# A change to a kernel

A Trainium2 kernel in raw Bass. Each change is traced through the code before it is run; then its result is given, and at the end why.

## The inputs

The reference program's inputs, by name, type and shape:

~~~text
L0_attn_embeddings: float32 [8, 256, 128]
L0_attn_Wq: float32 [16, 128, 8]
L0_attn_bq: float32 [16, 8]
L0_attn_Wk: float32 [16, 128, 8]
L0_attn_bk: float32 [16, 8]
L0_attn_Wv: float32 [16, 128, 8]
L0_attn_bv: float32 [16, 8]
L0_attn_Wo: float32 [128, 128]
L0_attn_bo: float32 [128]
L0_ffn_Wr: float32 [8, 128]
L0_ffn_br: float32 [8]
L0_ffn_W1: float32 [8, 512, 128]
L0_ffn_b1: float32 [8, 512]
L0_ffn_W2: float32 [8, 128, 512]
L0_ffn_b2: float32 [8, 128]
L0_ffn_gamma: float32 [128]
L0_ffn_beta: float32 [128]
L1_attn_miu_x: float32 [1, 1, 128]
L1_attn_lambda_: float32 [5, 1, 1, 128]
L1_attn_A_lora: float32 [128, 160]
L1_attn_B_lora: float32 [5, 32, 128]
L1_attn_td_miu: float32 [1, 1, 128]
L1_attn_td_A: float32 [128, 64]
L1_attn_td_B: float32 [64, 128]
L1_attn_u: float32 [2, 64]
L1_attn_Wr: float32 [128, 128]
L1_attn_Wk: float32 [128, 128]
L1_attn_Wv: float32 [128, 128]
L1_attn_Wg: float32 [128, 128]
L1_attn_Wo: float32 [128, 128]
L1_attn_gn_gamma: float32 [128]
L1_attn_gn_beta: float32 [128]
L1_ffn_theta: float32 [128, 128]
L1_ffn_phi: float32 [128, 128]
L1_ffn_theta_noise: float32 [128, 128]
L1_ffn_phi_noise: float32 [128, 128]
L2_attn_ln_gamma: float32 [128]
L2_attn_ln_beta: float32 [128]
L2_attn_w_qkv: float32 [128, 384]
L2_attn_b_qkv: float32 [384]
L2_attn_w_out: float32 [128, 128]
L2_attn_b_out: float32 [128]
L2_ffn_Wqkv: float32 [6, 128, 3072]
L2_ffn_q_scale: float32 [6, 64]
L2_ffn_k_scale: float32 [6, 64]
L2_ffn_Wo: float32 [6, 1024, 128]
L2_ffn_ln_g: float32 [6, 128]
L2_ffn_ln_b: float32 [6, 128]
L2_ffn_W1: float32 [6, 128, 682]
L2_ffn_b1: float32 [6, 682]
L2_ffn_W2: float32 [6, 341, 128]
L2_ffn_b2: float32 [6, 128]
L3_attn_Wqkv: float32 [128, 384]
L3_attn_Wout: float32 [128, 128]
L3_attn_bout: float32 [128]
L3_ffn_gate_kernel: float32 [128, 8]
L3_ffn_w0_kernel: float32 [8, 128, 256]
L3_ffn_w1_kernel: float32 [8, 128, 256]
L3_ffn_wo_kernel: float32 [8, 256, 128]
~~~

## The kernel

This version passes the check below. Parts that the changes do not touch are left out, as marked.

~~~python
from contextlib import ExitStack
import numpy as np
import concourse.bass as bass
from concourse import mybir
ALU = mybir.AluOpType
ACT = mybir.ActivationFunctionType
AX = mybir.AxisListType
F32 = mybir.dt.float32
BF16 = mybir.dt.bfloat16
U32 = mybir.dt.uint32
P = 128
D = 128
B, SEQ = 8, 256
TILES = B * SEQ // P
HALVES = SEQ // P
HEADS, DK = 16, 8
EPS = 1e-5
MASKED = -1e30
LARGEST = 3.4028234e38
class Signals:
# ... lines 21 to 23 left out
        self.per = per
# ... lines 25 to 27 left out
    def __call__(self, name, step, k=0):
        return self.sems[name], step * self.per[name] + (self.base[name] + k)
    def use(self, per):
        assert set(per) <= set(self.sems)
        self.per = per
# ... lines 33 to 45 left out
        self.eng, self.signals, self.name, self.step, self.n = eng, signals, name, step, 0
# ... lines 47 to 56 left out
class Chip:
    def __init__(self, nc, ctx, dram, loop_names):
# ... lines 59 to 65 left out
        self.minus_half = ctx.enter_context(nc.sbuf_tensor("minus_half", [P, 1], F32))
NORM_SIGNALS = dict(norm_chain=1, moments=1, var=1, rstd=1, xn=1, xT_psum=1, xT=1)
class Norm:
    def __init__(self, chip, ctx, tiles, turned=True):
        self.tiles = tiles
        sb = lambda name, shape: ctx.enter_context(chip.nc.sbuf_tensor(chip.tag + "norm_" + name, shape, F32))
        self.stats = sb("stats", [P, tiles, 6])
        self.moments = sb("moments", [P, tiles, 2])
        self.var = sb("var", [P, tiles])
        self.rstd = sb("rstd", [P, tiles])
# ... lines 76 to 80 left out
def norm_vector(nc, dve, sig, m, step, source, target, used, which="", settled=()):
    T = m.tiles
# ... lines 83 to 90 left out
    nc.vector.tensor_scalar(m.var[:, :], m.moments[:, :, 1], EPS, None, ALU.add).then_inc(sig["var" + which], 1)
    dve.wait_ge(*sig("rstd" + which, step, 1))
    for name in used:
        dve.wait_ge(*sig(name, step))
    for wait in settled:
# ... lines 96 to 100 left out
def norm_rstd(nc, pool, sig, chip, m, step, which=""):
    pool.wait_ge(*sig("var" + which, step, 1))
    nc.gpsimd.tensor_tensor(m.rstd[:, :], m.var[:, :], chip.minus_half[:, :].to_broadcast([P, m.tiles]), ALU.pow)\
      .then_inc(sig["rstd" + which], 1)
# ... lines 105 to 123 left out
def enter(chip, cossin):
    nc = chip.nc
    with ExitStack() as ctx:
        sb = lambda name, shape: ctx.enter_context(nc.sbuf_tensor("angle_" + name, shape, F32))
        parts, angle, turns = sb("parts", [P, 4, D]), sb("sum", [P, 2, D]), sb("turns", [P, 2, D])
        sig = chip.once
        sig.use(dict(loaded=64, chain=10, reduced=1, set=2, entered=16 * (L1_GROUPS + 1)))
# ... lines 131 to 135 left out
        def _(pool):
            chip.loop.seed(pool)
            nc.gpsimd.memset(chip.minus_half[:, :], -0.5).then_inc(sig["set"], 1)
# ... lines 139 to 170 left out
def stage_l1_ffn(chip, cossin):
    nc, sig = chip.nc, chip.loop
    sig.use(L1_FFN_SIGNALS)
    T = TILES // L1_GROUPS
    with ExitStack() as ctx:
# ... lines 176 to 184 left out
        def _(dve):
            def statistics(step):
# ... lines 187 to 194 left out
                nc.vector.tensor_scalar(norm.var[:, of(step)], norm.moments[:, of(step), 1], EPS, None, ALU.add).then_inc(sig["var"], 1)
            def normalize(step):
                dve.wait_ge(*sig("rstd", step, 1))
# ... lines 198 to 246 left out
        def _(pool):
            for step in range(L1_GROUPS):
                pool.wait_ge(*sig("var", step, 1))
                nc.gpsimd.tensor_tensor(norm.rstd[:, of(step)], norm.var[:, of(step)], chip.minus_half[:, :].to_broadcast([P, T]), ALU.pow)\
                  .then_inc(sig["rstd"], 1)
# ... lines 252 to 274 left out
EXPERTS = 8
TOKEN_TILES = 4
LOADS = 4
def moe_signals(gated, chunks):
    per = dict(NORM_SIGNALS, logits=1, routed=1, top=1, gap=1, exp_gap=1, h_psum=EXPERTS * chunks,
               hidden=EXPERTS * chunks, o_psum=EXPERTS, mixed=EXPERTS, x=1 if gated else 2, route_chain=10)
    if gated:
        per.update(silu=EXPERTS * chunks)
    else:
        per.update(rwT_psum=1, rwT=1, bias_psum=1, based=1, moments2=1, var2=1, rstd2=1, out_chain=3)
    return per
def stage_moe(chip, level):
    nc, T = chip.nc, TOKEN_TILES
    sig, loaded = chip.loop, chip.once
# ... lines 289 to 296 left out
    with ExitStack() as ctx:
# ... lines 298 to 306 left out
        if not gated:
            b_gate, b_up, b_down = sb("b_gate", [P, EXPERTS]), sb("b_up", [P, EXPERTS, chunks]), sb("b_down", [EXPERTS, D])
            gamma, beta = sb("gamma", [P, D]), sb("beta", [P, D])
# ... lines 310 to 415 left out
        def _(act):
# ... lines 417 to 422 left out
            def exp_gap(step):
                act.wait_ge(*sig("gap", step, 1))
                nc.scalar.activation(weights[:, :, 1:2], gap[:, :, :], ACT.Exp).then_inc(sig["exp_gap"], 1)
# ... lines 426 to 458 left out
        def _(pool):
            def deviation(step):
                pool.wait_ge(*sig("var", step, 1))
                nc.gpsimd.tensor_tensor(norm.rstd[:, of(step)], norm.var[:, of(step)], chip.minus_half[:, :].to_broadcast([P, T]), ALU.pow)\
                  .then_inc(sig["rstd"], 1)
# ... lines 464 to 473 left out
        def _(dve):
            def statistics(step):
                first = of(step).start
# ... lines 477 to 484 left out
                nc.vector.tensor_scalar(norm.var[:, of(step)], norm.moments[:, of(step), 1], EPS, None, ALU.add).then_inc(sig["var"], 1)
            def normalize(step):
                dve.wait_ge(*sig("rstd", step, 1))
# ... lines 488 to 491 left out
                first = of(step).start
# ... lines 493 to 569 left out
            def finish_mix(step, out):
# ... lines 571 to 575 left out
                out(nc.vector.tensor_tensor(mix, mix, gamma[:, :].rearrange("p (a d) -> p a d", a=1).to_broadcast(row), ALU.mult))
                nc.vector.tensor_tensor(mix, mix, beta[:, :].rearrange("p (a d) -> p a d", a=1).to_broadcast(row), ALU.add).then_inc(sig["x"], 1)
# ... lines 578 to 622 left out
def moe_loads(level):
    small = 2 if level == 3 else 7
    return dict(loaded=16 * small, **{f"experts{n}": 16 * (3 if level == 3 else 2) for n in range(LOADS)})
# ... lines 626 to 631 left out
def joined(a, prefix, parts):
    columns = []
    for name, width in parts:
        v = a.pop(prefix + name) if prefix + name in a else a[name]
        v = np.asarray(v, np.float32).reshape(v.shape[0], width)
        columns.append(np.concatenate([v, np.zeros((P - v.shape[0], width), np.float32)]))
    return np.concatenate(columns, axis=1)
GROUPS, BAND = 4, 32
PAIRS = HEADS // 2
ROOM = 3
_every = [("wq", D), ("wk", D), ("wv", D), ("heads_of", GROUPS)]
_softmax = [("bq", GROUPS), ("bk", GROUPS), ("aug_of", GROUPS), ("bv", D)]
_last = [("bo", D), ("wo", D)]
ATTN_PARTS = {0: _every + _softmax + _last, 2: [("gamma", 1), ("beta", 1)] + _every + _softmax + _last,
              3: _every + [("wq_swap", D), ("wk_swap", D), ("rope", 2 * SEQ)] + _last}
def attention_signals(level):
    per = dict(norm_chain=1, moments=1, var=1, rstd=1, xn=1, based=1, xT_psum=1, xT=1, proj=1, v_psum=1, v=1,
               first_scores=GROUPS, scores=PAIRS, probs=PAIRS, pvT=GROUPS, ctxr=2, ctx_psum=2, ctx_chain=2,
               context=2, ctxT_psum=1, ctxT=1, out_psum=1, x=1)
    if level == 3:
        per.update(flat=1, rope=1, rope_chain=2, k_heads=2, den_probs=GROUPS, den=GROUPS)
    else:
        per.update(heads=2, negmax=GROUPS, negmaxT=1, q_aug=2)
    if level == 2:
        per.update(norm_chain_a=1, moments_a=1, var_a=1, rstd_a=1, xn_a=1, residual=1)
    return per
def stage_attention(chip, level):
    nc, sig, once = chip.nc, chip.loop, chip.once
    causal, softmax = level != 2, level != 3
    cut = causal and softmax
    scale = float(DK) ** -0.5
    dram = chip.dram
    T = HALVES
    sig.use(attention_signals(level))
    once.use(dict(loaded=32, set=3 if softmax else 1))
    drained = "negmax" if softmax else "den_probs"
    with ExitStack() as ctx:
        sb = lambda name, shape, dt=F32: ctx.enter_context(nc.sbuf_tensor(chip.tag + name, shape, dt))
        ps = lambda name, shape: ctx.enter_context(nc.psum_tensor(chip.tag + name, shape, F32))
        pack = sb("pack", [P, sum(width for _, width in ATTN_PARTS[level])])
        tiles = views(pack, ATTN_PARTS[level])
        if not softmax:
            tiles["rope"] = tiles["rope"].rearrange("p (n s) -> p n s", n=2)
# ... lines 675 to 687 left out
        else:
            flat, k_heads, turned = sb("flat", [P, ROOM, 4, SEQ]), sb("k_heads", [P, ROOM, 2, GROUPS, SEQ]), sb("turned", [P, 2, 2, SEQ])
        v = sb("v", [P, ROOM, T, HEADS, BAND])
        negmax = sb("negmax", [P, T, P]) if softmax else None
        den_exp, den = (None, None) if softmax else (sb("den_exp", [P, 2, GROUPS, T, SEQ]), sb("den", [P, 3, T, HEADS]))
        probs = sb("probs", [P, HEADS, T * SEQ - (P if causal else 0)])
        ctxr = sb("ctxr", [P, 2, 2 * SEQ])
        rden, context, ctxT = sb("rden", [P, 2, 2 * T, GROUPS, 1]), sb("context", [P, T, GROUPS, GROUPS, DK]), sb("ctxT", [P, SEQ])
        quad = ps("quad", [P, GROUPS, T * SEQ])
        duo = ps("duo", [P, 2, T * SEQ])
        pvT = ps("pvT", [P, 2, SEQ])
        turn = ps("turn", [P, 4 * P])
        tokens2 = lambda bank: bank[:, 0:SEQ].rearrange("p (t d) -> p t d", t=T)
        kinds2 = lambda bank: bank.rearrange("p (n s) -> p n s", n=2)
        runs = lambda step: 0 <= step < B
# ... lines 703 to 710 left out
        def _(pe):
            def turn_free(*before):
                for name, step, count in before:
                    if runs(step) and name in sig.per:
                        pe.wait_ge(*sig(name, step, count))
                        return
            def duo_free(*before):
                for name, step, count in before:
                    if runs(step) and name in sig.per:
# ... lines 720 to 740 left out
            def first_score(step, g):
# ... lines 742 to 746 left out
                if cut:
                    for j in range(GROUPS):
                        nc.tensor.matmul(kinds2(quad[:, j, :])[:, :, 0:P], ident_bf[:, :],
                                         mask[:, :].rearrange("p (o s) -> p o s", o=1).to_broadcast([P, T, P]),
                                         start=True, stop=False, skip_group_check=True)
                for t in range(T):
                    for j in range(GROUPS):
                        band = slice(BAND * j, BAND * (j + 1))
                        if softmax:
                            query, key = q_heads[band, step % ROOM, g, :], k_heads[band, step % ROOM, g, :]
                        else:
                            query, key = flat[band, step % ROOM, 0, :], k_heads[band, step % ROOM, 0, g, :]
                        if cut:
                            ins = nc.tensor.matmul(quad[:, j, t * P:(2 * t + 1) * P], query[:, t * P:(t + 1) * P],
                                                   key[:, 0:(t + 1) * P], start=False, stop=True, skip_group_check=True)
                        else:
                            ins = nc.tensor.matmul(quad[:, j, t * SEQ:(t + 1) * SEQ], query[:, t * P:(t + 1) * P], key,
                                                   start=True, stop=True, skip_group_check=True)
# ... lines 765 to 771 left out
                ins.then_inc(sig["negmaxT"], 1)
            def score(step, n):
                if softmax and n % 4 == 0:
                    pe.wait_ge(*sig("q_aug", step, n // 4 + 1))
                elif n == 0:
                    pe.wait_ge(*sig("k_heads", step, 2))
                g, heads = n // 2, (2 * (n % 2), 2 * (n % 2) + 1)
                if causal:
                    for side in range(2):
                        nc.tensor.matmul(kinds2(duo[:, side, :])[:, :, 0:P], ident_bf[:, :],
                                         maskT[:, :].rearrange("p (o s) -> p o s", o=1).to_broadcast([P, T, P]),
                                         start=True, stop=False, skip_group_check=True)
                for t in range(T):
                    for side, j in enumerate(heads):
                        band = slice(BAND * j, BAND * (j + 1))
                        if softmax:
                            query, key = q_aug[band, step % ROOM, g, :], k_heads[band, step % ROOM, g, :]
                        else:
                            query, key = flat[band, step % ROOM, 2, :], k_heads[band, step % ROOM, 1, g, :]
                        first = t * P if causal else 0
                        ins = nc.tensor.matmul(duo[:, side, t * SEQ:(t + 1) * SEQ - first], key[:, t * P:(t + 1) * P],
                                               query[:, first:SEQ], start=not causal, stop=True, skip_group_check=True)
                ins.then_inc(sig["scores"], 1)
            def weigh(step, g):
                if step == 0 and g == 0:
                    pe.wait_ge(*once("set", 1))
                if g == 0:
                    pe.wait_ge(*sig("v", step, 1))
                    pe.wait_ge(*sig("ctxr", step))
                elif g == 2:
                    pe.wait_ge(*sig("ctxr", step, 1))
                pe.wait_ge(*sig("probs", step, 2 * g + 2))
                for t in range(T):
                    first = t * P if causal else 0
                    for j in range(GROUPS):
                        ins = nc.tensor.matmul(pvT[BAND * j:BAND * (j + 1), g % 2, first:SEQ], v[:, step % ROOM, t, GROUPS * g + j, :],
                                               probs[:, GROUPS * g + j, t * SEQ:(t + 1) * SEQ - first], start=t == 0, stop=t == T - 1,
                                               skip_group_check=True)
                ins.then_inc(sig["pvT"], 1)
# ... lines 811 to 828 left out
            def body(s):
# ... lines 830 to 834 left out
                if runs(s - 1):
                    duo_free(("probs", s - 1, 1))
# ... lines 837 to 842 left out
                if runs(s - 1):
                    duo_free(("probs", s - 1, 2))
# ... lines 845 to 848 left out
                if runs(s - 1):
                    duo_free(("probs", s - 1, 3))
                    score(s - 1, 3)
                if runs(s + 1):
                    duo_free(("probs", s - 1, 4), ("probs", s - 1, 3), ("probs", s - 1, 2), ("probs", s - 1, 1), ("probs", s - 2, 8), ("probs", s - 2, 7), ("probs", s - 2, 6), ("probs", s - 2, 5), ("rope", s, 1), ("heads", s, 2), ("probs", s - 2, 4), ("probs", s - 2, 3), ("probs", s - 2, 2), ("probs", s - 2, 1), ("probs", s - 3, 8), ("probs", s - 3, 7), ("probs", s - 3, 6), ("probs", s - 3, 5))
# ... lines 854 to 864 left out
                if runs(s - 1):
                    duo_free(("rope", s + 1, 1), ("heads", s + 1, 2), ("probs", s - 1, 4))
# ... lines 867 to 869 left out
                if runs(s - 1):
                    duo_free(("probs", s - 1, 5))
# ... lines 872 to 877 left out
                if runs(s - 1):
                    duo_free(("probs", s - 1, 6))
# ... lines 880 to 885 left out
                if runs(s - 1):
                    duo_free(("probs", s - 1, 7))
# ... lines 888 to 890 left out
                if runs(s):
                    duo_free(("probs", s - 1, 8), ("probs", s - 1, 7), ("probs", s - 1, 6), ("probs", s - 1, 5), ("rope", s + 1, 1), ("heads", s + 1, 2))
# ... lines 893 to 896 left out
        def _(act):
            def copy_xT(step):
# ... lines 899 to 903 left out
                if level == 2:
                    ins = nc.scalar.activation(xT[:, :], turn[:, 0:SEQ], ACT.Identity, bias=tiles["beta"][:, 0:1],
                                               scale=tiles["gamma"][:, 0:1])
# ... lines 907 to 909 left out
            def read_projection(step, half):
# ... lines 911 to 914 left out
                if softmax:
                    for g in (2 * half, 2 * half + 1):
                        for n, (to, bias) in enumerate(((q_heads, tiles["bq"]), (k_heads, tiles["bk"]))):
                            ins = nc.scalar.activation(to[:, step % ROOM, g, :], duo[:, 0, n * SEQ:(n + 1) * SEQ], ACT.Identity,
                                                       bias=bias[:, g:g + 1], scale=heads_of[:, g:g + 1])
# ... lines 920 to 928 left out
            def exponential(step, n):
# ... lines 930 to 933 left out
                nc.scalar.activation(to, duo[:, :, 0:T * SEQ - (P if causal else 0)], ACT.Exp, scale=scale).then_inc(sig["probs"], 1)
# ... lines 935 to 983 left out
        def _(pool):
            def power(m, step, which):
                pool.wait_ge(*sig("var" + which, step, 1))
                nc.gpsimd.tensor_tensor(m.rstd[:, of(step)], m.var[:, of(step)], chip.minus_half[:, :].to_broadcast([P, T]), ALU.pow)\
                  .then_inc(sig["rstd" + which], 1)
# ... lines 989 to 992 left out
            def add_bias(step):
# ... lines 994 to 1000 left out
                nc.gpsimd.tensor_tensor(xs, xs, bo[:, :].rearrange("p (a d) -> p a d", a=1).to_broadcast([P, T, D]), ALU.add)\
                  .then_inc(sig["based"], 1)
            def only_heads(step, kind):
# ... lines 1004 to 1006 left out
                keys = flat[:, step % ROOM, 2 * kind + 1:2 * kind + 2, :].to_broadcast([P, GROUPS, SEQ])
                of_group = heads_of[:, :].rearrange("p (g o) -> p g o", o=1).to_broadcast([P, GROUPS, SEQ])
# ... lines 1009 to 1029 left out
        def _(dve):
            def statistics(m, source, step, which):
                if step > 1:
                    dve.wait_ge(*sig("rstd" + which, step - 1))
                first = of(step).start
                for t in range(T):
                    ins = nc.vector.bn_stats(m.stats[:, first + t, :], source[:, t, :])
                ins.then_inc(sig["norm_chain" + which], 1)
                sig.apart(dve, "norm_chain" + which, step, 1)
                for t in range(T):
                    ins = nc.vector.bn_aggr(m.moments[:, first + t, :], m.stats[:, first + t, :])
                ins.then_inc(sig["moments" + which], 1)
                dve.wait_ge(*sig("moments" + which, step, 1))
                nc.vector.tensor_scalar(m.var[:, of(step)], m.moments[:, of(step), 1], EPS, None, ALU.add).then_inc(sig["var" + which], 1)
            def normalize(m, source, target, step, which):
                dve.wait_ge(*sig("rstd" + which, step, 1))
                first = of(step).start
                for t in range(T):
                    ins = nc.vector.tensor_scalar(target[:, t, :], source[:, t, :], m.moments[:, first + t, 0:1],
                                                  m.rstd[:, first + t:first + t + 1], ALU.subtract, ALU.mult)
# ... lines 1050 to 1065 left out
            def copy_v(step):
# ... lines 1067 to 1072 left out
                vh = turn[:, 0:SEQ].rearrange("p (t h c) -> p t h c", t=T, c=DK)
                if softmax:
                    bias = tiles["bv"][:, :].rearrange("p (o h c) -> p o h c", o=1, c=DK).to_broadcast([P, T, HEADS, DK])
                    ins = nc.vector.tensor_tensor(v[:, step % ROOM, :, :, 0:DK], vh, bias, ALU.add)
                else:
                    ins = nc.vector.tensor_copy(v[:, step % ROOM, :, :, 0:DK], vh)
                ins.then_inc(sig["v"], 1)
            def rotate(step):
                if step == 0:
                    dve.wait_ge(*once("loaded", 1))
                cos, sin = (tiles["rope"][:, n:n + 1, :].to_broadcast([P, 2, SEQ]) for n in range(2))
                dve.wait_ge(*sig("proj", step, 1))
                dve.wait_ge(*sig("rope", step))
                nc.vector.tensor_tensor(turned[:, 1], kinds2(duo[:, 1, :]), sin, ALU.mult).then_inc(sig["rope_chain"], 1)
# ... lines 1087 to 1090 left out
            def reduce(step, g):
                if softmax:
# ... lines 1093 to 1097 left out
                    if causal:
# ... lines 1099 to 1119 left out
            def divide(step, half):
# ... lines 1121 to 1131 left out
                for t in range(T):
                    ins = nc.vector.tensor_tensor(context[:, t, 2 * half:2 * half + 2, :, :], weighed[:, 2 * t:2 * t + 2, :, 0:DK],
                                                  to[:, 2 * t:2 * t + 2].to_broadcast([P, 2, GROUPS, DK]), ALU.mult)
# ... lines 1135 to 1138 left out
                xs = x_of(step)
                nc.vector.tensor_tensor(xs, tokens2(turn), xs, ALU.add).then_inc(sig["x"], 1)
            def body(s):
                if runs(s + 3):
                    first_statistics(s + 3)
                if runs(s - 1):
                    reduce(s - 1, 3)
                if level == 2 and runs(s + 1):
                    second_normalize(s + 1)
                if runs(s - 3):
                    add_output(s - 3)
                if softmax and runs(s - 1):
                    add_negmax(s - 1, 0)
                if softmax and runs(s - 1):
                    add_negmax(s - 1, 1)
                if runs(s):
                    reduce(s, 0)
                if runs(s - 2):
                    divide(s - 2, 0)
                if runs(s + 2):
                    first_normalize(s + 2)
                if runs(s):
                    reduce(s, 1)
                if runs(s - 2):
                    divide(s - 2, 1)
                if level == 2 and runs(s + 2):
                    second_statistics(s + 2)
                if runs(s + 1):
                    copy_v(s + 1)
                if not softmax and runs(s + 1):
                    rotate(s + 1)
                if runs(s):
                    reduce(s, 2)
            for s in range(-3, B + 3):
                body(s)
            dve.wait_ge(*sig("x", B - 1, 1))
    sig.ended(B)
    once.ended(1)
RW_HEADS, HS = 2, 64
LORA_R, TD_R = 32, 64
MIXES = 5
LANES = P // LORA_R
KEYS = 32
INNER_LEVELS, OUTER_LEVELS = 6, 3
MORE = 3
RW_SIGNALS = dict(norm_chain=1, moments=1, var=1, rstd=1, xn=1, xT_psum=1, xT=1, delta=2, xm=1, lora_psum=1, lora=1,
# ... lines 1185 to 1189 left out
RW_PARTS = [("miu_x", 1), ("lambda", MIXES), ("td_miu", 1), ("u", 1), ("gamma", 1), ("beta", 1), ("A", MIXES * LORA_R),
            ("B4", LANES * D), ("B5", D), ("td_A", TD_R), ("td_B", D), ("wr", D), ("wk", D), ("wv", D), ("wg", D), ("wo", D),
            ("level_masks", INNER_LEVELS * KEYS)]
def stage_rwkv(chip):
    nc, dram, sig, once = chip.nc, chip.dram, chip.loop, chip.once
    sig.use(RW_SIGNALS)
    once.use(dict(loaded=16, set=1))
    T = HALVES
    with ExitStack() as ctx:
# ... lines 1199 to 1201 left out
        tiles = views(pack, RW_PARTS)
# ... lines 1203 to 1221 left out
        runs = lambda step: 0 <= step < B
# ... lines 1223 to 1231 left out
        def _(pe):
# ... lines 1233 to 1255 left out
            def project_lora(step):
# ... lines 1257 to 1260 left out
                for f in range(MIXES):
                    at = f % LANES * LORA_R
                    ins = nc.tensor.matmul(turn[at:at + LORA_R, f // LANES, :], tiles["A"][:, f * LORA_R:(f + 1) * LORA_R], xm[:, :],
                                           start=True, stop=True, skip_group_check=True)
# ... lines 1265 to 1292 left out
            def level(step, n):
# ... lines 1294 to 1304 left out
                for b in range(SEQ // KEYS if n < INNER_LEVELS else SEQ // (2 * half)):
                    first = KEYS * b if n < INNER_LEVELS else 2 * half * b
# ... lines 1307 to 1399 left out
        def _(act):
# ... lines 1401 to 1423 left out
            def tanh_g(step):
                act.wait_ge(*sig("gv_psum", step, 1))
                act.wait_ge(*sig("gate", step))
                nc.scalar.activation(g_tanh[:, :], wide[:, 2, :], ACT.Tanh, scale=0.5).then_inc(sig["g_tanh"], 1)
# ... lines 1428 to 1432 left out
            def decays(step):
# ... lines 1434 to 1438 left out
                nc.scalar.activation(expw[:, :], wide[:, 2, :], ACT.Exp, bias=tiles["td_miu"][:, 0:1]).then_inc(sig["exp_w"], 1)
                act.wait_ge(*sig("exp_w", step, 1))
                nc.scalar.activation(power(step, 0), expw[:, :], ACT.Exp, scale=-1.0).then_inc(sig["decay"], 1)
# ... lines 1442 to 1465 left out
            def scale_y(step):
                act.wait_ge(*sig("ynT_psum", step, 1))
                act.wait_ge(*sig("gated", step))
                nc.scalar.activation(ynT[:, :], turn[:, 0, :], ACT.Identity, bias=tiles["beta"][:, 0:1],
                                     scale=tiles["gamma"][:, 0:1]).then_inc(sig["ynT"], 1)
# ... lines 1471 to 1494 left out
        def _(pool):
            def deviation(step):
                pool.wait_ge(*sig("var", step, 1))
                if step > 1:
                    pool.wait_ge(*sig("xn", step - 1))
                nc.gpsimd.tensor_tensor(norm.rstd[:, of(step)], norm.var[:, of(step)], chip.minus_half[:, :].to_broadcast([P, T]), ALU.pow)\
                  .then_inc(sig["rstd"], 1)
            def add_xT(step):
# ... lines 1503 to 1505 left out
                nc.gpsimd.tensor_tensor(mixd[:, step % 2, :, :], mixd[:, step % 2, :, :],
                                        xT[:, step % MORE:step % MORE + 1, :].to_broadcast([P, MIXES, SEQ]), ALU.add).then_inc(sig["mixed"], 1)
# ... lines 1508 to 1525 left out
            def y_deviation(step):
# ... lines 1527 to 1529 left out
                nc.gpsimd.tensor_tensor(y_rstd[:, step % 2, :], y_var[:, step % 2, :],
                                        chip.minus_half[:, :].to_broadcast([P, T * RW_HEADS]), ALU.pow).then_inc(sig["y_rstd"], 1)
# ... lines 1532 to 1558 left out
        def _(dve):
            def statistics(step):
                if step > 1:
                    dve.wait_ge(*sig("rstd", step - 1))
                    dve.wait_ge(*sig("xn", step - 1))
                first = of(step).start
# ... lines 1565 to 1572 left out
                nc.vector.tensor_scalar(norm.var[:, of(step)], norm.moments[:, of(step), 1], EPS, None, ALU.add).then_inc(sig["var"], 1)
            def normalize(step):
                dve.wait_ge(*sig("rstd", step, 1))
                if step > 1:
                    dve.wait_ge(*sig("xT_psum", step - 1))
                first = of(step).start
# ... lines 1579 to 1725 left out
REACH = QBLOCK + WINDOW
# ... lines 1727 to 1738 left out
STACK_ENTRY = dict(norm_chain=1, moments=1, var=1, rstd=1, xn=1, tok=1, z=2)
STACK_SIGNALS = dict(xsT=1, proj=CHUNKS + HALVES, square=CHUNKS, norm2=CHUNKS, half_turns=CHUNKS,
                     turn_sum=CHUNKS, clamped=CHUNKS, rnorm=CHUNKS, qk=CHUNKS, qkT_psum=2 * CHUNKS, qkT=2 * CHUNKS,
                     v=HALVES, banded=QUADS, vwin0=16 * VPIECES, vwin1=16 * VPIECES, scores=QUADS, negmax=QUADS, shifted=QUADS, probs=QUADS,
                     probsT_psum=LPAIRS, probsT=LPAIRS, pv=LPAIRS, rsum=LPAIRS, context=LPAIRS, ctxT_psum=4, ctxT=4,
                     out_psum=1, zc=2, fxs_psum=1, norm_chain=1, moments=1, var=1, rstd=1, xn=1, fxnT_psum=1, fxnT=1,
                     h_psum=FF_CHUNKS, gelu=FF_CHUNKS, hidden=FF_CHUNKS, f_psum=1, z=2, tok=1, leave=1, left=1)
STACK_LAYER = dict(wq=16, wk=16, wv=16, wo=16, ffn=48)
def stage_stack(chip):
    nc, dram, att, layer_sig, once = chip.nc, chip.dram, chip.loop, chip.layer, chip.once
    once.use(dict(set=4, loaded=64, tables=DEPTH, primed=2))
    with ExitStack() as ctx:
# ... lines 1751 to 1753 left out
        weights = dict(wq=sb("wq", [P, INNER]), wk=sb("wk", [P, INNER]), wv=sb("wv", [P, INNER]), wo=sb("wo", [P, LPAIRS, D]),
# ... lines 1755 to 1767 left out
        shifted, probs = sb("shifted", [P, 2, 2, 2 * HALVES, REACH]), sb("probs", [P, 2, 2, 2 * HALVES, REACH])
# ... lines 1769 to 1772 left out
        stats, moments = sb("stats", [P, HALVES, 6]), sb("moments", [P, HALVES, 2])
        var, rstd = sb("var", [P, HALVES]), sb("rstd", [P, HALVES])
# ... lines 1775 to 1790 left out
        runs = lambda step: not isinstance(step, int) or 0 <= step < STEPS
        follows = lambda step: not isinstance(step, int) or step > 0
        batch = lambda step: step if isinstance(step, int) and step < B else step % B
        def of_batch(part, step, columns):
            b = batch(step)
            if isinstance(b, int):
                return z[part, b, columns]
            return z[part, bass.ds(b, 1), columns].rearrange("p a s -> p (a s)")
        m = Norm(chip, ctx, TILES, turned=False)
        att.use(STACK_ENTRY)
        of_entry = lambda b: slice(b * HALVES, (b + 1) * HALVES)
        with nc.Block() as block:
            @block.gpsimd
            def _(pool):
                nc.gpsimd.memset(z[:, :, 0:1], 0.0).then_inc(once["set"], 1)
                nc.gpsimd.memset(zc[:, 0:1], 0.0).then_inc(once["set"], 1)
                for b in range(B):
                    pool.wait_ge(*att("var", b, 1))
                    nc.gpsimd.tensor_tensor(m.rstd[:, of_entry(b)], m.var[:, of_entry(b)], chip.minus_half[:, :].to_broadcast([P, HALVES]), ALU.pow)\
                      .then_inc(att["rstd"], 1)
                nc.gpsimd.memset(v_win[:, :, :, :], 1.0).then_inc(once["set"], 1)
                nc.gpsimd.memset(v[:, :, :, LD:LD + 1], 1.0).then_inc(once["set"], 1)
                pool.wait_ge(*once("set", 1))
            @block.tensor
            def _(pe):
                for b in range(B):
                    pe.wait_ge(*att("xn", b, 1))
# ... lines 1818 to 1824 left out
                for h in range(2):
                    nc.tensor.matmul(score_psum[:, h, 0:2 * HALVES * REACH], ident_bf[:, :],
                                     band[:, :, :].rearrange("p t k -> p (t k)"), start=True, stop=True,
                                     skip_group_check=True).then_inc(once["primed"], 1)
                pe.wait_ge(*once("primed", 1))
            @block.scalar
            def _(act):
                act.wait_ge(*once("set", 0, 2))
                for b in range(B):
                    act.wait_ge(*att("tok", b, 1))
                    bank = (flip, turn)[b % 2]
                    nc.scalar.activation(z[low, b, 0:SEQ], bank[low, 0:SEQ], ACT.Copy).then_inc(att["z"], 1)
                    nc.scalar.activation(z[high, b, 1:SEQ + 1], bank[high, 0:SEQ], ACT.Copy).then_inc(att["z"], 1)
                act.wait_ge(*att("z", B))
            @block.vector
            def _(dve):
                def statistics(b):
# ... lines 1842 to 1849 left out
                    nc.vector.tensor_scalar(m.var[:, of_entry(b)], m.moments[:, of_entry(b), 1], EPS, None, ALU.add).then_inc(att["var"], 1)
                def normalize(b):
                    dve.wait_ge(*att("rstd", b, 1))
                    for t in range(b * HALVES, (b + 1) * HALVES):
                        ins = nc.vector.tensor_scalar(tokens[:, t, :], chip.x[:, t, :], m.moments[:, t, 0:1], m.rstd[:, t:t + 1],
                                                      ALU.subtract, ALU.mult)
                    ins.then_inc(att["xn"], 1)
                def table(layer):
                    nc.vector.tensor_tensor(tables[:, layer], base[:, :, :, :], rows[:, layer].to_broadcast([P, 4, HALVES, LD]), ALU.mult)\
# ... lines 1859 to 1880 left out
        att.ended(B, [name for name in STACK_ENTRY if name not in ("tok", "z")])
        once.ended(1)
        att.use(STACK_SIGNALS)
        block = ctx.enter_context(nc.Block())
        @block.sync
        def _(sp):
# ... lines 1887 to 1907 left out
            with sp.Fori(0, DEPTH - 1) as layer:
                first = layer * B
                with sp.Fori(1, B - 2) as b:
                    both(first + b)
                load(layer + 1, "wq", "wq", *att("proj", first + 7, 2))
                load(layer + 1, "wk", "wk", *att("proj", first + 7, 4))
                load(layer + 1, "wv", "wv", *att("proj", first + 7, 6))
                both(first + 6)
                both(first + 7)
                load(layer + 1, "wo", "wo", *att("out_psum", first + 7, 1))
                both(first + 8)
                for name in ("w1", "w2", "cols"):
                    load(layer + 1, name, "ffn", *att("z", first + 7 + B, 2))
# ... lines 1921 to 1925 left out
        def _(pe):
# ... lines 1927 to 1975 left out
            def turn_probs(step, n):
                pe.wait_ge(*att("probs", step, n // 2 + 1))
# ... lines 1978 to 1983 left out
            def weigh(step, n):
# ... lines 1985 to 1988 left out
                for h in range(2):
                    for t in range(HALVES):
                        for c in range(2):
                            block = slice(c * QBLOCK, (c + 1) * QBLOCK)
                            ins = nc.tensor.matmul(pv[block, h, t, :], probsT[:, n % 2, h, t, block],
                                                   v_win[:, 2 * t + c, 2 * n + h, :], start=True, stop=True,
                                                   skip_group_check=True)
# ... lines 1996 to 2148 left out
            for b in range(B):
                pe.wait_ge(att["leave"], att.base["leave"] + b + 1)
# ... lines 2151 to 2157 left out
        def _(act):
# ... lines 2159 to 2188 left out
            def exponential(step, m):
# ... lines 2190 to 2192 left out
                nc.scalar.activation(probs[:, m % 2], shifted[:, m % 2], ACT.Exp).then_inc(att["probs"], 1)
# ... lines 2194 to 2302 left out
            for b in range(B):
# ... lines 2304 to 2307 left out
                nc.scalar.activation(straight[high, b % 4, :], z[high, b, 1:SEQ + 1], ACT.Copy).then_inc(att["leave"], 1)
        @block.gpsimd
        def _(pool):
# ... lines 2311 to 2326 left out
            def scale(step, n):
# ... lines 2328 to 2332 left out
            def deviation(step):
                pool.wait_ge(*att("var", step, 1))
                nc.gpsimd.tensor_tensor(rstd[:, :], var[:, :], chip.minus_half[:, :].to_broadcast([P, HALVES]), ALU.pow)\
                  .then_inc(att["rstd"], 1)
# ... lines 2337 to 2371 left out
        def _(dve):
# ... lines 2373 to 2398 left out
            def shift(step, m):
# ... lines 2400 to 2404 left out
                if m > 1 or follows(step):
                    dve.wait_ge(*att("probs", step, m - 1))
# ... lines 2407 to 2425 left out
            def statistics(step):
# ... lines 2427 to 2435 left out
                nc.vector.tensor_scalar(var[:, :], moments[:, :, 1], EPS, None, ALU.add).then_inc(att["var"], 1)
            def normalize(step):
                dve.wait_ge(*att("rstd", step, 1))
# ... lines 2439 to 2525 left out
    att.ended(STEPS, [name for name in STACK_SIGNALS if name not in ("tok", "leave", "left")])
    att.ended(2 * B, ["tok"])
    att.ended(B, ["z", "leave", "left"])
# ... lines 2529 to 2533 left out
def loop_signals():
    stages = [moe_signals(gated, 1) for gated in (False, True)] + [attention_signals(level) for level in (0, 2, 3)]
    return sorted(set().union(*stages, L1_FFN_SIGNALS, RW_SIGNALS, STACK_ENTRY, STACK_SIGNALS))
def program(nc, dram, out, stages):
    with ExitStack() as ctx:
        chip = Chip(nc, ctx, dram, loop_signals())
        cossin = ctx.enter_context(nc.sbuf_tensor("cossin", [P, 2, D], F32))
        enter(chip, cossin)
        for number, (level, part) in enumerate(stages):
# ... lines 2543 to 2554 left out
        end.use(dict(loaded=16))
# ... lines 2556 to 2574 left out
def layout(inputs):
    w = {name: np.asarray(a) for name, a in inputs.items()}
    a = {"x": w["L0_attn_embeddings"], "ident": np.eye(P, dtype=np.float32)}
# ... lines 2578 to 2580 left out
    a["iota"] = rows(np.arange(EXPERTS, dtype=np.float32))
# ... lines 2582 to 2595 left out
def attention_layout(w, a, rows):
    bf16 = mybir.dt.np(BF16)
    a["ident_bf"] = np.eye(P, dtype=np.float32).astype(bf16)
    above = np.triu(np.full((P, P), MASKED, np.float32), 1)
    a["mask"], a["maskT"] = above.astype(bf16), np.ascontiguousarray(above.T).astype(bf16)
# ... lines 2601 to 2603 left out
    a["heads_of"] = (row // DK == group).astype(np.float32)
    a["aug_of"] = (row == DK * ((group + 1) % GROUPS)).astype(np.float32)
    def of_heads(v, elsewhere=0.0):
        return np.where(a["heads_of"] > 0, mixed(v.reshape(1, D)).T, elsewhere).astype(np.float32)
# ... lines 2608 to 2621 left out
    a["A3_wq_swap"], a["A3_wk_swap"] = mixed(q3[:, pairs]), mixed(k3[:, pairs])
    a["A3_wo"], a["A3_bo"] = w["L3_attn_Wout"], rows(w["L3_attn_bout"])
    theta = np.power(np.float32(10000.0), (-2.0 * (np.arange(DK // 2, dtype=np.float32) - 1.0) / DK).astype(np.float32))
    angle = (np.arange(SEQ, dtype=np.float32)[:, None] * theta.astype(np.float32)[None, :]).astype(np.float64)
    sign = np.tile([-1.0, 1.0], DK // 2)
    tables = [np.repeat(np.cos(angle), 2, axis=1), np.repeat(np.sin(angle), 2, axis=1) * sign]
    a["A3_rope"] = np.stack([np.tile(t, HEADS).astype(np.float32).T for t in tables], axis=1)
    for level, parts in ATTN_PARTS.items():
        a[f"A{level}_pack"] = joined(a, f"A{level}_", parts)
    a["masks"] = np.concatenate([a["ident_bf"], a.pop("mask"), a.pop("maskT")], axis=1)
    del a["heads_of"], a["aug_of"]
def rwkv_layout(w, a):
    column = lambda v: v.reshape(D, 1)
    a["RW_miu_x"], a["RW_td_miu"], a["RW_u"] = (column(w["L1_attn_" + n]) for n in ("miu_x", "td_miu", "u"))
# ... lines 2636 to 2638 left out
    lanes = np.zeros((LANES, LORA_R, LANES, D), np.float32)
# ... lines 2640 to 2644 left out
    key, query = np.arange(P)[:, None, None] % KEYS, np.arange(KEYS)[None, None, :]
    size = 1 << np.arange(INNER_LEVELS)[None, :, None]
    within = (key // size == query // size) & (key % size < size // 2) & (query % size >= size // 2)
    a["RW_level_masks"] = np.where(size == 1, key == query, within).astype(np.float32).reshape(P, INNER_LEVELS * KEYS)
    a["RW_pack"] = joined(a, "RW_", RW_PARTS)
def stack_layout(w, a):
# ... lines 2651 to 2656 left out
    w2 = np.zeros((depth, FF_CHUNKS * P, D), np.float32)
    w2[:, :FF] = t["W2"]
    a["T_w2"] = w2.reshape(depth, FF_CHUNKS, P, D).transpose(0, 2, 1, 3)
    b1 = np.zeros((depth, 2, FF_CHUNKS * P), np.float32)
# ... lines 2661 to 2666 left out
    half = np.arange(0, LD, 2, dtype=np.float32)
    inv_freq = (1.0 / np.power(np.float32(10000.0), half / LD)).astype(np.float32)
    n = np.arange(SEQ, dtype=np.float32)
    freqs = (n[:, None] * inv_freq[None, :]).astype(np.float64)
    factor = ((half + 0.4 * LD) / (1.4 * LD)).astype(np.float64)[None, :] ** ((n - SEQ // 2) / (WINDOW // 2))[:, None]
    cos, sin, factor = (np.concatenate([v, v], axis=1) for v in (np.cos(freqs), np.sin(freqs), factor))
    sin = sin * np.where(np.arange(LD) < LD // 2, -1.0, 1.0)
    base = np.stack([8 * cos * factor, 8 * sin * factor, cos / factor, sin / factor])
    a["T_base"] = base.astype(np.float32).reshape(4, HALVES, P, LD).transpose(2, 0, 1, 3)
# ... lines 2676 to 2678 left out
    blocks = [np.where(seen & (key + QBLOCK * n >= 0), 0.0, MASKED) for n in range(BLOCKS)]
    band = np.stack([np.concatenate(blocks[2 * t:2 * t + 2], axis=0) for t in range(HALVES)], axis=1)
    a["T_band"] = np.tile(band, (1, 2, 1)).astype(mybir.dt.np(BF16))
~~~

## The check

Each version is built for the chip and then run in the instruction-level simulator with its race detector on. The run must end, and the outputs must be finite and agree with the reference within bounds. A version can fail by a data race, a semaphore race, a deadlock, NaN or inf, wrong values, a read of memory that it has not written, or a refusal by the build. The simulator fills memory that was never written with NaN and refuses most reads of bytes that still belong to an earlier tile.

## Change 1, to the kernel above

~~~diff
--- before.py
+++ after.py
@@ -1797,7 +1797,7 @@
                 return z[part, b, columns]
             return z[part, bass.ds(b, 1), columns].rearrange("p a s -> p (a s)")
         m = Norm(chip, ctx, TILES, turned=False)
-        att.use(STACK_ENTRY)
+        att.use(dict(STACK_ENTRY, leave=1))
         of_entry = lambda b: slice(b * HALVES, (b + 1) * HALVES)
         with nc.Block() as block:
             @block.gpsimd
@@ -1806,8 +1806,7 @@
                 nc.gpsimd.memset(zc[:, 0:1], 0.0).then_inc(once["set"], 1)
                 for b in range(B):
                     pool.wait_ge(*att("var", b, 1))
-                    nc.gpsimd.tensor_tensor(m.rstd[:, of_entry(b)], m.var[:, of_entry(b)], chip.minus_half[:, :].to_broadcast([P, HALVES]), ALU.pow)\
-                      .then_inc(att["rstd"], 1)
+                    pass
                 nc.gpsimd.memset(v_win[:, :, :, :], 1.0).then_inc(once["set"], 1)
                 nc.gpsimd.memset(v[:, :, :, LD:LD + 1], 1.0).then_inc(once["set"], 1)
                 pool.wait_ge(*once("set", 1))
@@ -1830,6 +1829,11 @@
             @block.scalar
             def _(act):
                 act.wait_ge(*once("set", 0, 2))
+                for b in range(B):
+                    act.wait_ge(*att("var", b, 1))
+                    nc.scalar.activation(m.moments[:, of_entry(b), 1], m.var[:, of_entry(b)], ACT.Ln).then_inc(att["leave"], 1)
+                    act.wait_ge(*att("leave", b, 1))
+                    nc.scalar.activation(m.rstd[:, of_entry(b)], m.moments[:, of_entry(b), 1], ACT.Exp, scale=-0.5).then_inc(att["rstd"], 1)
                 for b in range(B):
                     act.wait_ge(*att("tok", b, 1))
                     bank = (flip, turn)[b % 2]
~~~

### Trace

1. Hunks in order.
 - Hunk 1: `att.use(dict(STACK_ENTRY, leave=1))` gives the entry phase a per-step count of 1 for semaphore `leave`.
 - Hunk 2: Pool's pow into `m.rstd[:, of_entry(b)]` and its `rstd` increment become `pass`; the `var` wait stays.
 - Hunk 3: ACT gains eight trips. Each waits `var`, writes Ln of `m.var` into `m.moments[:, of_entry(b), 1]` with +1 on `leave`, waits `leave`, then writes Exp with scale -0.5 into `m.rstd` with +1 on `rstd`.

2. Are names and operands legal? `use` asserts `set(per) <= set(self.sems)`. `loop_signals()` includes `STACK_SIGNALS`, which holds `leave=1`, so the semaphore exists. `m.var[:, of_entry(b)]` is [128, 2] and `m.moments[:, of_entry(b), 1]` is [128, 2] with a step of two elements. All are fp32 in SBUF, which ACT may read and write. Ln then Exp(-0.5·) gives var^-0.5, and var is at least about 1e-5, so no log of zero arises. Legal and numerically reasonable.

3. Is the Ln write ordered against VectorE's use of `moments`? VectorE reads column 1 in the `tensor_scalar` that ends `.then_inc(att["var"], 1)`. ACT waits for `att("var", b, 1)`, that is base+1 for b=0, base+5 for b=4 and base+8 for b=7. The read is therefore complete. `normalize(b)` reads only column 0 (`m.moments[:, t, 0:1]`), after `rstd`. Other batches use other tiles (b=0: 0 and 1; b=7: 14 and 15). No overlap.

4. Is Exp ordered behind Ln on the same engine? Ln increments `leave`, and, where the semaphore stands at its base on entry, the wait is base+b+1, met exactly by the Ln of trip b: base+1, base+5, base+8. Only ACT's Ln operations increment it in this phase, in order. Where the semaphore stands at its base on entry, the handoff is sound.

5. Does moving `rstd` make a cycle? Each ACT trip needs `var` b from VectorE, and VectorE's `normalize(b)` needs `rstd` b. The token copies, with `att("tok", b, 1)`, now come after all eight trips. PE may hold at a bank until `z` arrives, but printed `normalize` writes `tokens[:, t, :]` with a separate t per tile and waits only on `rstd`. VectorE's driving order and lines 1842 to 1849 are left out; no printed line makes VectorE wait on `tok` or `z` before `var` 7. No cycle is shown. Pool's remaining `var` waits are harmless.

6. What value does `leave` carry out of the entry phase? It is base+8 after eight trips. The phase closes with `att.ended(B, [name for name in STACK_ENTRY if name not in ("tok", "z")])`. That list comes from `STACK_ENTRY` itself, which has no `leave`. The merged dict was passed to `use` only. So `att.base["leave"]` is not advanced by the eight increments. The body of `ended` is left out, but the name is not given to it.

7. Who waits on `leave` later? At the end of the main block PE runs `pe.wait_ge(att["leave"], att.base["leave"] + b + 1)` for b in 0..7. The thresholds are base+1, base+5 for b=4, and base+8 for b=7. The semaphore already stands at base+8, with the entry block ended. All eight waits pass at once.

8. What did those waits guard? ACT's closing loop copies `z[high, b, 1:SEQ + 1]` into `straight[high, b % 4, :]` with +1 on `leave`. Its first increment now takes the count to base+9, which PE never awaits. PE's lines 2151 to 2157 are left out, so the exact read of `straight` is not printed; the wait on `leave` is what stands between ACT's copy and PE's work on that batch. For b=0 PE goes ahead while the copy may not have been issued. The architecture page of the Trainium skill says the engines run in parallel and synchronize only through semaphores, so PE's read and ACT's write are unordered.

9. Could another printed line order them? PE's preceding main-loop waits concern other signals of the last steps; ACT's `straight` copies come after its own main loop and signal only `leave`. Nothing printed closes it. Is it a semaphore race instead? The early increments finish before the main block starts, and all increments after the seed come from ACT in order, so the wait is deterministically stale rather than ambiguous.

10. Weighing: the entry computation itself holds where `leave` stands at its base on entry, but the eight uncounted `leave` increments empty PE's closing waits on every schedule. The forecast is a data race between ACT's writes of `straight` and PE's reads. A read of unwritten `straight` or NaN is a possible consequence of the same fault, ranked second; a semaphore race ranks lower.

Verdict before the run: it fails with a data race (chance of passing: 4 in 100).

### Result

The version failed with a data race.

~~~text
RaceCondition: Single-core race (core 0)
READ(stage6_qk) without proper synchronization with prior op WRITE(stage6_qk) which is Activation instruction #2746, but this READ is only synchronized with Activation instructions through #2745.
Prior Instruction I-12991 : ACT Activation wait:S[loop_z]>=99 out=[dt.float32@stage6_qk_set+2048:[[4096, 64], [1, 256]]] in=[dt.float32@stage6_z_set:[[2056, 64], [1, 256]], 0, 1, 0] func=ActivationFunctionType.Copy 
Current Instruction I-12249 :  PE Matmult wait:S[loop_leave]>=2 out=[dt.float32@stage6_flip_set:[[512, 128], [1, 128]]] in=[dt.float32@ident_set:[[128, 128], [1, 128]], dt.float32@stage6_qk_set+2048:[[4096, 128], [1, 128]]] start_tensor_calc=True stop_tensor_calc=True is_transpose=True tile_size=(128, 128) tile_position=(0, 0) 
~~~

## Trying a fix

Steps 6 to 8 found it. The PE Matmult I-12249 waits for `S[loop_leave]>=2`, a threshold the entry phase's eight increments already meet, and reads `stage6_qk` unordered behind ACT's copy I-12991 (#2746). The closing `att.ended` must count `leave` too.

~~~diff
--- before.py
+++ after.py
@@ -1883,5 +1883,5 @@
                     sp.dma_start(weights[name][:], layer_view(dram["T_" + name], 0)).then_inc(layer_sig["ffn"], 16)
                 sp.wait_ge(*once("loaded", 1))
-        att.ended(B, [name for name in STACK_ENTRY if name not in ("tok", "z")])
+        att.ended(B, [name for name in STACK_ENTRY if name not in ("tok", "z")] + ["leave"])
         once.ended(1)
         att.use(STACK_SIGNALS)
~~~

With `leave` at one per step in the entry phase, `ended` likely advances its base by 8, so PE's closing thresholds become old base+9 to old base+16, met only by ACT's copies into `straight`. The body of `ended` is left out, a small risk. Values computed through Ln and Exp have not been compared yet, since the race stopped the run; their error should be far inside the bounds. Chance of passing: 92 in 100.

The patched version passed the check.

The run confirms that passing `leave` to the entry phase's `att.ended` clears the race, and that the Ln and Exp route agrees with the reference within bounds. How far inside is not shown, since neither the bounds nor the errors are printed. The patched version was not run on a chip. The patch cures the fault, and gives up no overlap and no part of the change. By the printed lines, adding `leave=1` to `STACK_ENTRY` would serve as well, since the list given to `att.ended` is built from it; that was not run.

## Why change 1 failed

The deciding rule comes from the code: a wait orders only what its count represents, and the count is measured from a base that must have moved past every earlier increment that the threshold itself does not add. Before the change no printed line after the seed raised `leave` ahead of ACT's closing copies, so the unmoved base was true.

A chip would be harmed too: engines synchronize only through semaphores, so PE could transpose stale `qk` bytes.

The trace in hindsight. Steps 6 and 7 decided it, and they hold.

Step 5 rested on VectorE's left-out driving order; the patched version ran through the entry phase and ended, so no deadlock lay there. Step 2's numerical judgement is borne out by the same run. Step 6 inferred the effect of `ended` from its argument list; the stale wait in the message, and the pass once the name was added, bear that out. Steps 8 and 9 rested on PE's left-out read of `straight`; the message shows that read in `stage6_qk`. The write that it names reads `z` without the one-column offset of the printed `high` copy, so it is likely the matching copy of the `low` half in the left-out lines, which PE's wait on `leave` guards as well. Step 10's unwritten read did not come first; whether it could occur was not run.

To carry over. When a phase increments a semaphore that a later phase waits on, check that the base of the later waits is advanced past those increments; otherwise waits computed from that base can be met early.
